# A change to a kernel

A Trainium2 kernel in raw Bass. Each change is traced through the code before it is run; then its result is given, and at the end why.

## The inputs

From the reference program:

~~~python
kernel_name = 'mk_decoder_preln_d2_seqx_r8_70d41b'
~~~

The reference program's inputs, by name, type and shape:

~~~text
x: float32 [64, 128, 128]
ctx_1024: float32 [64, 77, 128]
mask_BxS2_ik0: int32 [64, 77]
L0_attn_w_qkv: float32 [384, 128]
L0_attn_b_qkv: float32 [384]
L0_attn_w_out: float32 [128, 128]
L0_attn_b_out: float32 [128]
L0_xattn_ln_g: float32 [128]
L0_xattn_ln_b: float32 [128]
L0_xattn_Wq: float32 [128, 1024]
L0_xattn_Wkv: float32 [128, 2048]
L0_xattn_Wm: float32 [128, 1024]
L0_xattn_Wo: float32 [1024, 128]
L0_xattn_bo: float32 [128]
L0_ffn_router_w: float32 [8, 128]
L0_ffn_w1: float32 [8, 128, 512]
L0_ffn_b1: float32 [8, 512]
L0_ffn_w2: float32 [8, 512, 128]
L0_ffn_b2: float32 [8, 128]
L1_attn_W1: float32 [128, 512]
L1_attn_b1: float32 [512]
L1_attn_W2: float32 [128, 128]
L1_attn_b2: float32 [128]
L1_attn_gamma: float32 [128]
L1_attn_beta: float32 [128]
L1_xattn_Wq: float32 [128, 128]
L1_xattn_bq: float32 [128]
L1_xattn_Wk: float32 [128, 128]
L1_xattn_bk: float32 [128]
L1_xattn_Wv: float32 [128, 128]
L1_xattn_bv: float32 [128]
L1_xattn_Wo: float32 [128, 128]
L1_xattn_bo: float32 [128]
L1_ffn_w_gate: float32 [352, 128]
L1_ffn_w_up: float32 [352, 128]
L1_ffn_w_down: float32 [128, 352]
~~~

## The kernel

This version passes the check below. Parts that the changes do not touch are left out, as marked.

~~~python
from contextlib import ExitStack
import numpy as np
import concourse.bass as bass
from concourse import mybir
F32 = mybir.dt.float32
BF16 = mybir.dt.bfloat16
I32 = mybir.dt.int32
U32 = mybir.dt.uint32
ALU = mybir.AluOpType
ACT = mybir.ActivationFunctionType
AX = mybir.AxisListType
B, S, D = 64, 128, 128
H, DH = 16, 8
NG, NU = 4, 4
CK = 77
XH, XD = 16, 64
INNER = XH * XD
NP = XH // 2
E, FF = 8, 512
CAP = -(-3 * B * S // (2 * E))
GI = 352
# ... lines 22 to 25 left out
def due(value):
    return not isinstance(value, int) or value > 0
def inside(b):
    return not isinstance(b, int) or 0 <= b < B
class Memory:
# ... lines 31 to 38 left out
    def sbuf(self, name, shape, dt=F32):
        return self.ctx.enter_context(self.nc.sbuf_tensor(f"{self.stage}_{name}", list(shape), dt))
    def psum(self, name, shape, dt=F32):
        return self.ctx.enter_context(self.nc.psum_tensor(f"{self.stage}_{name}", list(shape), dt))
    def sem(self, name):
        self.sems.append(self.nc.alloc_semaphore(f"{self.stage}_{name}"))
        return self.sems[-1]
def over_sequences(eng, step, n=B, head=2, tail=2):
    for b in range(head):
        step(b, b % 2, False)
    with eng.Fori(head // 2, (n - tail) // 2) as j:
        for r in range(2):
# ... lines 51 to 56 stand in the diff
    with eng.Fori(head // 4, (n - tail) // 4) as j:
        for r in range(4):
            step(4 * j + r, r)
    for b in range(n - tail, n):
        step(b, b % 4)
def wait_for_loads(nc, loaded, pairs):
    with nc.Block() as block:
        @block.sync
        def _(sp):
            sp.wait_ge(loaded, 16 * len(pairs))
def bcast(row, parts=128):
    return row.rearrange("(a n) -> a n", a=1).broadcast_to([parts, row.shape[0]])
class NormBuffers:
    def __init__(self, mem, name="ln"):
        self.stats = mem.sbuf(f"{name}_stats", [128, 2, 6])
# ... lines 72 to 75 left out
        self.stats_done = mem.sem(f"{name}_stats_done")
# ... lines 77 to 79 left out
        self.xn_done = mem.sem(f"{name}_xn_done")
def norm_statistics(dve, ln, x, b, p, waited=False):
    if not waited and due(b - 1):
        dve.wait_ge(ln.xn_done, b - 1)
    dve.bn_stats(ln.stats[:, p], x).then_inc(ln.stats_done, 1)
    dve.wait_ge(ln.stats_done, b + 1)
def norm_moments(dve, ln, p):
    dve.bn_aggr(ln.mv[:, p], ln.stats[:, p]).then_inc(ln.moments_done, 1)
def norm_rsqrt(pool, ln, consts, b, p):
# ... lines 89 to 94 left out
def norm_apply(dve, ln, x, b, p):
    dve.wait_ge(ln.rstd_done, b + 1)
    dve.tensor_scalar(ln.xn[:, p], x, ln.mv[:, p, 0:1], ln.rstd[:, p:p + 1], ALU.subtract, ALU.mult)\
        .then_inc(ln.xn_done, 1)
def causal_attention_weights(mem, w):
    wT = mem.sbuf("wT", [128, 5, 128])
    woT = mem.sbuf("woT", [128, 128])
    bias = mem.sbuf("bias", [128, 4])
    bv = mem.sbuf("bv", [128, 128])
    bo = mem.sbuf("bo", [128, 128])
    rope = mem.sbuf("rope", [128, 4, 128])
    mask32 = mem.sbuf("mask32", [128, NG, 128])
    own = mem.sbuf("own", [128, NU])
    loads = [(wT[:], w["a_wT"]), (woT[:], w["a_woT"]), (bias[:], w["a_bias"]),
# ... lines 109 to 111 left out
def stage_causal_attention(nc, X, w, consts, tiles, later, rest, rest_loaded):
    with ExitStack() as ctx:
        mem = Memory(nc, ctx, "a")
        wT, woT, bias, bv, bo, rope, mask32, own = tiles
        mask = mem.sbuf("mask", [128, NG, 128], BF16)
# ... lines 117 to 119 left out
        kx = mem.sbuf("kx", [128, 2, NU, 128])
        vx = mem.sbuf("vx", [128, 2, NU, 128])
        low = mem.sbuf("low", [128, NG, NU])
        sums = mem.sbuf("sums", [128, NG, NU])
        rec = mem.sbuf("rec", [128, NG, NU])
        pr = mem.sbuf("pr", [128, NG, NU, 128])
        pn = mem.sbuf("pn", [128, NG, NU, 128])
        prT = mem.sbuf("prT", [128, 2, NG, NU, 128])
        oT = mem.sbuf("oT", [128, 128])
        sc = mem.psum("sc", [128, NG, 512])
        tr = mem.psum("tr", [128, 2, 512])
        pf = mem.psum("pf", [128, 512])
        pm = mem.psum("pm", [128, 512])
        p_xT, p_v, p_y, po = pf[:, 0:128], pm[:, 0:128], pm[:, 128:256], pm[:, 256:384]
        ready = mem.sem("ready")
        xT_made, xT_copied = mem.sem("xT_made"), mem.sem("xT_copied")
        proj_made, v_made = mem.sem("proj_made"), mem.sem("v_made")
        turned, roped = mem.sem("turned"), mem.sem("roped")
        kx_made, vx_made = mem.sem("kx_made"), mem.sem("vx_made")
        scored, low_found, exped = mem.sem("scored"), mem.sem("low_found"), mem.sem("exped")
        rec_made, pn_made = mem.sem("rec_made"), mem.sem("pn_made")
        tr_made, prT_act, prT_dve = mem.sem("tr_made"), mem.sem("prT_act"), mem.sem("prT_dve")
        pv_made, oT_made = mem.sem("pv_made"), mem.sem("oT_made")
        y_made, y_added, bo_added = mem.sem("y_made"), mem.sem("y_added"), mem.sem("bo_added")
        ln = NormBuffers(mem, "ln")
        with nc.Block() as block:
            @block.sync
            def _(sp):
                for dst, src in rest:
                    sp.dma_start(dst, src).then_inc(rest_loaded, 16)
                for pairs, loaded in later:
                    for dst, src in pairs:
                        sp.dma_start(dst, src).then_inc(loaded, 16)
            @block.tensor
            def _(pe):
                def transpose_x(b, p):
                    pe.wait_ge(ln.xn_done, b + 1)
                    if due(4 * b):
                        pe.wait_ge(turned, 4 * b)
                    pe.transpose(p_xT, ln.xn[:, p], consts.ident[:]).then_inc(xT_made, 1)
                def project_qk(b):
                    pe.wait_ge(xT_copied, b + 1)
                    for n in range(4):
                        last = pe.matmul(pf[:, 128 * n:128 * n + 128], wT[:, n], xT[:], start=True, stop=True)
                    last.then_inc(proj_made, 1)
                def project_v(b):
                    pe.wait_ge(xT_copied, b + 1)
                    if due(b):
                        pe.wait_ge(vx_made, b)
                    if due(b - 1):
                        pe.wait_ge(y_added, b - 1)
                    pe.matmul(p_v, xT[:], wT[:, 4], start=True, stop=True).then_inc(v_made, 1)
                def score(b, p, half):
                    n = 4 * b + 2 * half
                    if due(n - 2):
                        pe.wait_ge(exped, n - 2)
                    pe.wait_ge(roped, b + 1)
                    pe.wait_ge(kx_made, b + 1)
# ... lines 178 to 195 left out
                def values(b, p):
# ... lines 197 to 207 left out
                def project_out(b):
                    pe.wait_ge(oT_made, b + 1)
                    pe.matmul(p_y, oT[:], woT[:], start=True, stop=True).then_inc(y_made, 1)
# ... lines 211 to 239 left out
            def _(dve):
                def statistics(b, p):
                    if due(b - 1):
                        dve.wait_ge(ln.xn_done, b - 1)
                    dve.bn_stats(ln.stats[:, p], X[:, b]).then_inc(ln.stats_done, 1)
# ... lines 245 to 276 left out
                def invert(b, g):
                    n = 4 * b + g
                    if due(n - 3):
                        dve.wait_ge(pn_made, n - 3)
                    dve.wait_ge(exped, n + 1)
                    dve.reciprocal(rec[:, g], sums[:, g]).then_inc(rec_made, 1)
                def copy_probs(b, p, g):
                    if due(b - 1):
                        dve.wait_ge(pv_made, b - 1)
                    dve.wait_ge(tr_made, 4 * b + g + 1)
                    dve.tensor_copy(prT[:, p, g].rearrange("p u k -> p (u k)"), tr[:, g % 2]).then_inc(prT_dve, 1)
                def copy_out(b):
                    if due(b):
                        dve.wait_ge(y_made, b)
                    dve.wait_ge(pv_made, b + 1)
                    dve.tensor_copy(oT[:], po).then_inc(oT_made, 1)
                def residual(b):
                    dve.wait_ge(bo_added, b + 1)
                    dve.wait_ge(y_made, b + 1)
                    dve.tensor_tensor(X[:, b], p_y, X[:, b], ALU.add).then_inc(y_added, 1)
# ... lines 297 to 365 left out
                def copy_probs(b, p, g):
                    if due(b - 1):
                        act.wait_ge(pv_made, b - 1)
                    act.wait_ge(tr_made, 4 * b + g + 1)
                    act.activation(prT[:, p, g], tr[:, g % 2].rearrange("p (u k) -> p u k", u=NU), ACT.Copy)\
                        .then_inc(prT_act, 1)
# ... lines 372 to 384 left out
                def spread_keys(b, p):
                    pool.wait_ge(roped, b + 1)
                    if due(4 * b - 4):
                        pool.wait_ge(scored, 4 * b - 4)
                    pool.tensor_tensor(kx[:, p], qk[:, p, 1].unsqueeze(1).broadcast_to([128, NU, 128]),
                                       own[:].unsqueeze(2).broadcast_to([128, NU, 128]), ALU.mult).then_inc(kx_made, 1)
# ... lines 391 to 397 left out
                def add_bias(b):
                    pool.wait_ge(ln.xn_done, b + 1)
                    pool.tensor_tensor(X[:, b], X[:, b], bo[:], ALU.add).then_inc(bo_added, 1)
# ... lines 401 to 427 left out
    bo = mem.sbuf("bo", [128, 128])
# ... lines 429 to 433 left out
    loads = [(wq[:].rearrange("p a b -> p (a b)"), w["b_wq"]),
            (wk[:].rearrange("p a b -> p (a b)"), wkv[:, 0:INNER]),
            (wv[:].rearrange("p a b -> p (a b)"), wkv[:, INNER:2 * INNER]),
            (wm[:].rearrange("p a b -> p (a b)"), w["b_wm"]),
            (wo[:], w["b_wo"].rearrange("(i p) d -> p i d", p=128)),
            (gain[:], w["b_gain"]), (bo[:], bcast(w["b_bo"])), (rwT[:], w["r_wT"]), (tri[:], w["tri"]),
            (rank[:], bcast(w["rank"])), (base[:], bcast(w["base"]))]
    return (wq, wk, wv, wm, wo, gain, bo, rwT, tri, rank, base), loads
def stage_memory_attention(nc, X, w, consts, tiles):
    KN = S + CK
    NJ = 4
    with ExitStack() as ctx:
        mem = Memory(nc, ctx, "b")
        wq, wk, wv, wm, wo, gain, bo, rwT, tri, rank, base = tiles
# ... lines 448 to 487 left out
        kT = mem.sbuf("kT", [128, 2, NP, KN])
        vt = mem.sbuf("vt", [128, 2, INNER])
        vm = mem.sbuf("vm", [128, 2, INNER])
        low = mem.sbuf("low", [128, 2, 4])
        sums = mem.sbuf("sums", [128, 2, 4])
        rec = mem.sbuf("rec", [128, 2, 4])
        pr = mem.sbuf("pr", [128, 2, 4, 256])
        pn = mem.sbuf("pn", [128, 2, 4, 256])
        prT = mem.sbuf("prT", [128, 2, 2, 2, 2, 128])
        oT = mem.sbuf("oT", [128, 2, NP, 128])
        sc = mem.psum("sc", [128, 2, 2, 512])
        tr = mem.psum("tr", [128, 512])
        pj = mem.psum("pj", [128, 2, 512])
        pm = mem.psum("pm", [128, 512])
        po, p_y = pm[:, 0:256], pm[:, 256:384]
# ... lines 503 to 505 left out
        scored, low_found, exped = mem.sem("scored"), mem.sem("low_found"), mem.sem("exped")
        rec_made, normed = mem.sem("rec_made"), mem.sem("normed")
        tr_made, prT_made = mem.sem("tr_made"), mem.sem("prT_made")
        pv_made, oT_made = mem.sem("pv_made"), mem.sem("oT_made")
        y_made, y_added, bo_added = mem.sem("y_made"), mem.sem("y_added"), mem.sem("bo_added")
        ln = NormBuffers(mem, "ln")
# ... lines 512 to 641 left out
                def project_out(b, p):
                    pe.wait_ge(oT_made, NJ * b + NJ)
                    for i in range(NP):
                        last = pe.matmul(p_y, oT[:, p, i], wo[:, i], start=i == 0, stop=i == NP - 1)
                    last.then_inc(y_made, 1)
# ... lines 647 to 725 left out
                def residual(b):
                    dve.wait_ge(bo_added, b + 1)
                    dve.wait_ge(y_made, b + 1)
                    dve.tensor_tensor(X[:, b], p_y, X[:, b], ALU.add).then_inc(y_added, 1)
# ... lines 730 to 1022 left out
                def add_bias(b):
                    pool.wait_ge(ln.xn_done, b + 1)
                    pool.tensor_tensor(X[:, b], X[:, b], bo[:], ALU.add).then_inc(bo_added, 1)
# ... lines 1026 to 1076 left out
def stage_experts(nc, X, w, consts, tiles):
    T = 4
# ... lines 1079 to 1082 left out
        mem = Memory(nc, ctx, "e")
# ... lines 1084 to 1093 left out
        py = mem.psum("py", [128, 2, 512])
        w_loaded = [mem.sem("w_loaded0"), mem.sem("w_loaded1")]
        x_loaded = [mem.sem("x_loaded0"), mem.sem("x_loaded1")]
        xT_made, xT_copied = mem.sem("xT_made"), mem.sem("xT_copied")
# ... lines 1098 to 1101 left out
        tiles = lambda t: t.rearrange("(g t p) d -> g p t d", t=T, p=128)
# ... lines 1103 to 1200 left out
                def copy_xT(j, k):
                    if due(NF * (N * j + k - 1)):
                        dve.wait_ge(h_made, NF * (N * j + k - 1))
                    dve.wait_ge(xT_made, N * j + k + 1)
                    dve.tensor_copy(xT[:, k % 2], px[:, k % 2]).then_inc(xT_copied, 1)
# ... lines 1206 to 1229 left out
    part = mem.sbuf("part", [128, 3])
    own = mem.sbuf("own", [128, NU])
    loads = [(w1[:].rearrange("p a b -> p (a b)"), w["d_w1"]), (w2[:], w["d_w2"]), (b2[:], bcast(w["d_b2"])),
            (gain[:], w["d_gain"]), (rows[:], w["d_rows"]), (ones[:], w["d_ones"]), (part[:], w["d_part"]),
            (own[:], w["d_own"])]
    return (w1, w2, b2, gain, rows, ones, part, own), loads
def stage_silu_attention(nc, X, w, consts, tiles):
# ... lines 1237 to 1239 left out
    with ExitStack() as ctx:
        mem = Memory(nc, ctx, "d")
        w1, w2, b2, gain, rows, ones, part, own = tiles
        parts = mem.sbuf("parts", [128, 3, 256], BF16)
        rest = mem.sbuf("rest", [128, 256])
        biases = mem.sbuf("biases", [128, 640], BF16)
# ... lines 1246 to 1252 left out
        vx = mem.sbuf("vx", [128, 4, NU, 128])
# ... lines 1254 to 1265 left out
        sc = mem.psum("sc", [128, NG, 512])
        pq = mem.psum("pq", [128, 512])
        po = mem.psum("po", [128, 512])
        px = mem.psum("px", [128, 512])
        pz = mem.psum("pz", [128, 512])
        p_v, p_qku, p_z, p_y = pq[:, 0:128], pq[:, 128:512], pz[:, 0:128], pz[:, 128:256]
# ... lines 1272 to 1277 left out
        eps_added, rstd_done, xn_done = mem.sem("eps_added"), mem.sem("rstd_done"), mem.sem("xn_done")
        xT_made, xT_copied, proj_made = mem.sem("xT_made"), mem.sem("xT_copied"), mem.sem("proj_made")
        qk_acted, vx_made, qx_made = mem.sem("qk_acted"), mem.sem("vx_made"), mem.sem("qx_made")
        scored, at_made, pv_made = mem.sem("scored"), mem.sem("at_made"), mem.sem("pv_made")
        zT_made, y_made = mem.sem("zT_made"), mem.sem("y_made")
        const_added, y_added = mem.sem("const_added"), mem.sem("y_added")
        steps = dict(n=B + 2, head=4, tail=10)
        with nc.Block() as block:
            @block.tensor
            def _(pe):
                def transpose_x(b, p):
                    pe.wait_ge(xn_done, b + 1)
                    if due(b):
                        pe.wait_ge(xT_copied, b)
                    pe.transpose(px[:, 0:128], xn[:, p], consts.ident[:]).then_inc(xT_made, 1)
# ... lines 1293 to 1348 left out
            def _(act):
                def copy_xT(b, p):
                    if due(b - 1):
                        act.wait_ge(proj_made, b - 1)
                    act.wait_ge(xT_made, b + 1)
                    act.activation(xT[:, p], px[:, 0:128], ACT.Copy).then_inc(xT_copied, 1)
# ... lines 1355 to 1360 left out
                def spread_values(b, r):
# ... lines 1362 to 1392 left out
            def _(dve):
# ... lines 1394 to 1400 left out
                def statistics(b, p):
                    dve.bn_stats(x_stats[:, p], X[:, b]).then_inc(x_seen, 1)
# ... lines 1403 to 1411 left out
                def spread_queries(b, r):
                    if due(b - 1):
                        dve.wait_ge(scored, b - 1)
                    dve.wait_ge(qk_acted, b + 1)
                    dve.tensor_tensor(qx[:, r % 2], qku[:, r, 0].unsqueeze(1).broadcast_to([128, NU, 128]),
                                      own[:].unsqueeze(2).broadcast_to([128, NU, 128]), ALU.mult).then_inc(qx_made, 1)
                def gate_z(b, r):
                    if due(b):
                        dve.wait_ge(y_made, b)
                    dve.wait_ge(pv_made, b + 1)
                    dve.scalar_tensor_tensor(out=zT[:], in0=po[:, 0:128], scalar=1.0 / S, in1=qku[:, r, 2],
                                             op0=ALU.mult, op1=ALU.mult).then_inc(zT_made, 1)
                def residual(b, p):
                    dve.wait_ge(const_added, b + 1)
                    dve.wait_ge(rstd_done, b + 7)
                    dve.scalar_tensor_tensor(out=X[:, b], in0=p_y, scalar=rstd[:, p, 1:2], in1=X[:, b],
                                             op0=ALU.mult, op1=ALU.add).then_inc(y_added, 1)
# ... lines 1429 to 1481 left out
                dve.memset(vx[:], 0.0).then_inc(zeroed, 1)
                dve.wait_ge(zeroed, 1)
                for b in range(AHEAD):
                    dve.wait_ge(early_fetched[b], 16)
                    dve.scalar_tensor_tensor(out=X[:, b], in0=early[:, b], scalar=consts.gate[:, b:b + 1],
                                             in1=X[:, b], op0=ALU.mult, op1=ALU.add).then_inc(combined, 1)
                    if b < LEAD:
# ... lines 1489 to 1491 left out
                        statistics(b, b % 2)
# ... lines 1493 to 1498 left out
            def _(pool):
                def add_const(b):
                    pool.wait_ge(xn_done, b + 1)
                    pool.tensor_tensor(X[:, b], X[:, b], const[:], ALU.add).then_inc(const_added, 1)
                def fetch(b, dst, offset, sem):
                    pool.indirect_dma_start(out=dst, out_offset=None, in_=answers,
                                            in_offset=bass.IndirectOffsetOnAxis(ap=offset, axis=0),
                                            bounds_check=E * CAP - 1, oob_is_err=False).then_inc(sem, 16)
                def invert(n, p):
                    pool.wait_ge(moments_done, n + 1)
                    pool.tensor_tensor(var_eps[:, p], mv[:, p, :, 1], consts.eps[:].broadcast_to([128, 2]), ALU.add)\
                        .then_inc(eps_added, 1)
                    pool.wait_ge(eps_added, n + 1)
                    pool.tensor_tensor(rstd[:, p], var_eps[:, p], consts.minus_half[:].broadcast_to([128, 2]), ALU.pow)\
                        .then_inc(rstd_done, 1)
                def step(b, r):
# ... lines 1515 to 1522 left out
                    if inside(b + 4) or inside(b - 2):
                        invert(b + 4, r % 2)
# ... lines 1525 to 1527 left out
                    fetch(b, got[:, b % 4], consts.get_slot[:, b:b + 1], fetched[b % 4])
                for b in range(LEAD):
                    invert(b, b % 2)
                pool.wait_ge(prepared, 10)
                over_fours(pool, step, **steps)
def context_attention_weights(mem, w):
    wT = mem.sbuf("wT", [128, 3, 128])
    woT = mem.sbuf("woT", [128, 128])
# ... lines 1536 to 1552 stand in the diff
        cT = mem.sbuf("cT", [128, 2, CK])
# ... lines 1554 to 1574 stand in the diff
        proj_made, v_made = mem.sem("proj_made"), mem.sem("v_made")
# ... lines 1576 to 1584 stand in the diff
        with nc.Block() as block:
            @block.sync
            def _(sp):
                def step(b, p, last):
                    if due(b - 1):
                        sp.wait_ge(v_made, b - 1)
                    sp.dma_start(cT[:, p], w["ctxT"][b]).then_inc(c_loaded[p], 16)
                over_sequences(sp, step)
            @block.tensor
            def _(pe):
                def transpose_x(b, p):
                    pe.wait_ge(ln.xn_done, b + 1)
                    if due(2 * b):
                        pe.wait_ge(qk_made, 2 * b)
                    pe.transpose(p_xT, ln.xn[:, p], consts.ident[:]).then_inc(xT_made, 1)
                def project_qk(b, p):
                    pe.wait_ge(c_loaded[p], 8 * b + 16 if p == 0 else 8 * b + 8)
                    pe.wait_ge(xT_copied, b + 1)
                    pe.matmul(pf[:, 0:128], wT[:, 0], xT[:], start=True, stop=True)
                    pe.matmul(pf[:, 128:128 + CK], wT[:, 1], cT[:, p], start=True, stop=True).then_inc(proj_made, 1)
# ... lines 1605 to 1786 stand in the diff
                    if due(b):
# ... lines 1788 to 1868 stand in the diff
class Fp4Buffers:
    def __init__(self, mem, name, v, t, power=None):
        n, nb = v.shape[1], t.shape[1]
        self.v, self.t = v, t
        self.on_act = power is None
        self.n = 5 if self.on_act else 6
        self.scale = mem.sbuf(f"{name}_scale", [128, 2, nb])
        self.power = mem.sbuf(f"{name}_power", [128, n])[:] if self.on_act else power
# ... lines 1877 to 1887 left out
def per_block(t):
    return t.unsqueeze(2).broadcast_to([t.shape[0], t.shape[1], QB])
def fp4_step(dve, f, x, b, p, k):
# ... lines 1891 to 1896 left out
    if k == 1:
        if due(b - 1):
            dve.wait_ge(f.q_done, b - 1)
        op = dve.tensor_scalar(f.scale[:, p], f.t, 1.0 / 6.0, 1e-12, ALU.mult, ALU.max)
    if k == 2:
        op = dve.reciprocal(f.t, f.scale[:, p])
    if k == 3:
        if due(b):
            dve.wait_ge(f.sum_done, b)
        op = dve.tensor_tensor(blocks(f.v), blocks(x), per_block(f.t), ALU.mult)
# ... lines 1907 to 1910 left out
    if k == 5:
        if due(b - 1):
            dve.wait_ge(f.round_done, b - 1)
        op = dve.tensor_scalar(f.magic[:, p], f.power, 1.0, FP4_MAGIC, ALU.max, ALU.mult)
    op.then_inc(f.steps, 1)
def fp4_magic(act, f, consts, b, p):
# ... lines 1917 to 1922 left out
    act.activation(f.magic[:, p], f.magic[:, p], ACT.Identity, bias=consts.magic[:, 1:2]).then_inc(f.magic_done, 1)
# ... lines 1924 to 1932 left out
def fp4_round(eng, f, b, p, q_read):
    if due(b):
        eng.wait_ge(f.q_done, b)
    eng.wait_ge(f.sum_done, b + 1)
    eng.tensor_tensor(f.rounded[:], f.sum[:, p], f.magic[:, p], ALU.subtract).then_inc(f.round_done, 1)
    if due(b - 1):
        eng.wait_ge(q_read, b - 1)
    eng.wait_ge(f.round_done, b + 1)
    eng.tensor_tensor(blocks(f.q[:, p]), blocks(f.rounded[:]), per_block(f.scale[:, p]), ALU.mult)\
        .then_inc(f.q_done, 1)
def fp4_weights_raw(mem, w):
    raw = mem.sbuf("raw", [128, 3, 3 * 128])
    loads = [(raw[:, 2, 0:GI], w["g_down"])]
# ... lines 1946 to 1948 left out
def stage_fp4_ffn(nc, X, w, consts, tiles):
    with ExitStack() as ctx:
        mem = Memory(nc, ctx, "g")
        wT = mem.sbuf("wT", [128, 2, GI])
# ... lines 1953 to 1960 left out
        pm, ph = pt[:, 384:512], pt[:, 0:384]
        pg = mem.psum("pg", [128, 512])
        pu = mem.psum("pu", [128, 2, 512])
        py = mem.psum("py", [128, 512])
# ... lines 1965 to 1967 left out
        xT_made, xT_copied = mem.sem("xT_made"), mem.sem("xT_copied")
        gu_made, gated_done, h_done = mem.sem("gu_made"), mem.sem("gated_done"), mem.sem("h_done")
        hT_made, hT_copied = mem.sem("hT_made"), mem.sem("hT_copied")
        y_made, y_added, stored = mem.sem("y_made"), mem.sem("y_added"), mem.sem("stored")
# ... lines 1972 to 1975 left out
        ln = NormBuffers(mem, "ln")
# ... lines 1977 to 1980 left out
        with nc.Block() as block:
            @block.sync
            def _(sp):
                rows = w["out"].rearrange("b t d -> t b d")
                for n in range(B // 8):
                    sp.wait_ge(y_added, 8 * n + 8)
# ... lines 1987 to 2021 left out
                def step(b, p, last):
                    if inside(b + 1):
                        up(b + 1, 1 - p)
                    if inside(b - 1):
                        down(b - 1, 1 - p)
# ... lines 2027 to 2030 left out
            def _(act):
                def normalise(b, p):
# ... lines 2033 to 2035 left out
                    act.activation(ln.xn[:, p], X[:, b], ACT.Identity, bias=shift[:, p:p + 1],
                                   scale=ln.rstd[:, p:p + 1]).then_inc(ln.xn_done, 1)
                def copy_xT(b):
                    if due(b):
                        act.wait_ge(gu_made, b)
                    act.wait_ge(xT_made, b + 1)
                    act.activation(xT[:], pm, ACT.Copy).then_inc(xT_copied, 1)
# ... lines 2043 to 2077 left out
                def residual(b):
                    dve.wait_ge(y_made, b + 1)
                    dve.tensor_tensor(X[:, b], py[:, 0:128], X[:, b], ALU.add).then_inc(y_added, 1)
# ... lines 2081 to 2150 left out
    pf = mem.psum("pf", [128, 512])
    fp4 = Fp4Buffers(mem, "w", pf[:, 0:NW], pf[:, NW:NW + NW // QB])
    pt = mem.psum("pt", [128, 2, 512])
    made, copied = mem.sem("made"), mem.sem("copied")
# ... lines 2155 to 2184 left out
        self.ident = mem.sbuf("ident", [128, 128])
        self.ident_bf = mem.sbuf("ident_bf", [128, 128], BF16)
# ... lines 2187 to 2198 left out
        mem = Memory(nc, ctx, "all")
        w = w | {n: nc.dram_tensor(n, (E * CAP, D), F32, kind="Internal").ap() for n in ("scratch_x", "scratch_y")}
        X = mem.sbuf("X", [128, B, D])
        consts = Consts(mem)
# ... lines 2203 to 2211 left out
        loads, rest = [eighths[0], (consts.ident[:], w["ident"])], eighths[1:]
# ... lines 2213 to 2232 left out
        stage_causal_attention(nc, X, w, consts, first[1], [(pairs, loaded) for _, _, pairs, loaded in later],
                               rest, rest_loaded)
        for stage, tiles, pairs, loaded in later:
# ... lines 2236 to 2243 left out
    head = feature // DH
# ... lines 2245 to 2255 left out
    scale = -1.0 / np.sqrt(DH)
# ... lines 2257 to 2303 left out
~~~

## The check

Each version is built for the chip and then run in the instruction-level simulator with its race detector on. The run must end, and the outputs must be finite and agree with the reference within bounds. A version can fail by a data race, a semaphore race, a deadlock, NaN or inf, wrong values, a read of memory that it has not written, or a refusal by the build. The simulator fills memory that was never written with NaN and refuses most reads of bytes that still belong to an earlier tile. The race detector takes semaphore waits and drains, with what follows from them, as order. Queue order serves between TensorE's matmuls and transposes, except in the row-tile case below; on another engine it does not order a compute instruction's write after an earlier compute instruction's read, whatever the distance. It also counts as data races, when nothing orders them, two engines on one PSUM bank and 32-partition quadrant, reads included; two matmuls from different row tiles of one tiling mode into one bank and quadrant; and two Pool instructions in which different Q7 cores both read or both write the same 16 partitions, the cores being counted from each operand's start partition. A wait on an engine's compute instruction covers its earlier compute instructions. Most reads of SBUF or PSUM bytes last written under another tensor's name are refused, padding included.

## Change 1, to the kernel above

~~~diff
--- before.py
+++ after.py
@@ -51,6 +51,14 @@
             step(2 * j + r, r, False)
     for b in range(n - tail, n):
         step(b, b % 2, b == n - 1)
+def over_sequences_and_ends(eng, step, before, after, head=2, tail=6):
+    for b in range(-before, head):
+        step(b, b % 2)
+    with eng.Fori(head // 2, (B - tail) // 2) as j:
+        for r in range(2):
+            step(2 * j + r, r)
+    for b in range(B - tail, B + after):
+        step(b, b % 2)
 def over_fours(eng, step, n, head, tail):
     for b in range(head):
         step(b, b % 4)
@@ -1536,17 +1544,17 @@
     bias = mem.sbuf("bias", [128, 2])
     bv = mem.sbuf("bv", [128, 128])
     bo = mem.sbuf("bo", [128, 128])
-    hsel = mem.sbuf("hsel", [128, H])
+    own = mem.sbuf("own", [128, NU])
     mask = mem.sbuf("mask", [128, B, CK], I32)
     loads = [(wT[:], w["f_wT"]), (woT[:], w["f_woT"]), (bias[:], w["f_bias"]), (bv[:], bcast(w["f_bv"])),
-            (bo[:], bcast(w["f_bo"])), (hsel[:], w["hsel"]),
+            (bo[:], bcast(w["f_bo"])), (own[:], w["d_own"]),
             (mask[:].rearrange("p b k -> p (b k)"), bcast(w["mask"].rearrange("b k -> (b k)")))]
-    return (wT, woT, bias, bv, bo, hsel, mask), loads
+    return (wT, woT, bias, bv, bo, own, mask), loads
 def stage_context_attention(nc, X, w, consts, tiles):
     KP = 96
     with ExitStack() as ctx:
         mem = Memory(nc, ctx, "f")
-        wT, woT, bias, bv, bo, hsel, mask = tiles
+        wT, woT, bias, bv, bo, own, mask = tiles
         allowed = mem.sbuf("allowed", [128, B, CK])
         valid = mem.sbuf("valid", [128, B])
         neg = mem.sbuf("neg", [128, 2, CK], BF16)
@@ -1554,21 +1562,21 @@
         xT = mem.sbuf("xT", [128, 128])
         qT = mem.sbuf("qT", [128, 2, 128])
         kT = mem.sbuf("kT", [128, 2, CK])
-        kx = mem.sbuf("kx", [128, 2, NU, NG, CK])
+        kx = mem.sbuf("kx", [128, 2, NU, CK])
+        part = mem.sbuf("part", [128, 128], BF16)
         vx = mem.sbuf("vx", [128, 2, NU, 128])
-        low = mem.sbuf("low", [128, 2, NG])
-        sums = mem.sbuf("sums", [128, 2, NG])
-        rec = mem.sbuf("rec", [128, 2, NG])
-        pr = mem.sbuf("pr", [128, 2, NG, CK])
-        pn = mem.sbuf("pn", [128, 2, NG, KP])
-        prT = mem.sbuf("prT", [128, 2, NG, 128])
+        low = mem.sbuf("low", [128, NG, NU])
+        sums = mem.sbuf("sums", [128, NG, NU])
+        rec = mem.sbuf("rec", [128, NG, NU])
+        pr = mem.sbuf("pr", [128, NG, NU, CK])
+        pn = mem.sbuf("pn", [128, NG, NU, KP])
+        prT = mem.sbuf("prT", [128, 2, NG, NU, 128])
         oT = mem.sbuf("oT", [128, 128])
-        sc = mem.psum("sc", [128, 2, 512])
+        sc = mem.psum("sc", [128, NG, 512])
         tr = mem.psum("tr", [128, 2, 512])
-        po = mem.psum("po", [128, 512])
         pf = mem.psum("pf", [128, 512])
         pm = mem.psum("pm", [128, 512])
-        p_xT, p_v, p_y = pf[:, 256:384], pm[0:CK, 0:128], pm[:, 128:256]
+        p_xT, p_v, p_y, po = pf[:, 256:384], pm[0:CK, 0:128], pm[:, 128:256], pm[:, 256:384]
         ready, found_valid = mem.sem("ready"), mem.sem("found_valid")
         c_loaded = [mem.sem("c_loaded0"), mem.sem("c_loaded1")]
         xT_made, xT_copied = mem.sem("xT_made"), mem.sem("xT_copied")
@@ -1576,9 +1584,8 @@
         neg_made, qk_made = mem.sem("neg_made"), mem.sem("qk_made")
         kx_made, vx_made = mem.sem("kx_made"), mem.sem("vx_made")
         scored, low_found, exped = mem.sem("scored"), mem.sem("low_found"), mem.sem("exped")
-        rec_made = mem.sem("rec_made")
-        pn_even, pn_odd = mem.sem("pn_even"), mem.sem("pn_odd")
-        tr_made, prT_made = mem.sem("tr_made"), mem.sem("prT_made")
+        rec_made, pn_made = mem.sem("rec_made"), mem.sem("pn_made")
+        tr_made, prT_act, prT_dve = mem.sem("tr_made"), mem.sem("prT_act"), mem.sem("prT_dve")
         pv_made, oT_made = mem.sem("pv_made"), mem.sem("oT_made")
         y_made, y_added, bo_added = mem.sem("y_made"), mem.sem("y_added"), mem.sem("bo_added")
         ln = NormBuffers(mem, "ln")
@@ -1605,182 +1612,171 @@
                 def project_v(b, p):
                     if due(b):
                         pe.wait_ge(vx_made, b)
-                    if due(b - 2):
-                        pe.wait_ge(y_added, b - 2)
+                    if due(b - 1):
+                        pe.wait_ge(y_added, b - 1)
                     pe.matmul(p_v, cT[:, p], wT[:, 2], start=True, stop=True).then_inc(v_made, 1)
-                def score(b, p, u):
-                    n = 4 * b + u
-                    if due(n - 1):
-                        pe.wait_ge(exped, n - 1)
+                def score(b, p, half):
+                    n = 4 * b + 2 * half
+                    if due(n - 2):
+                        pe.wait_ge(exped, n - 2)
                     pe.wait_ge(neg_made, b + 1)
                     pe.wait_ge(qk_made, 2 * b + 2)
-                    pe.wait_ge(kx_made, n + 1)
-                    dst = sc[:, u % 2, 0:NG * CK]
-                    pe.matmul(dst, consts.ident_bf[:], neg[:, p].unsqueeze(1).broadcast_to([128, NG, CK]),
-                              start=True, stop=False)
-                    pe.matmul(dst, qT[:, p], kx[:, p, u], start=False, stop=True).then_inc(scored, 1)
-                def transposes(b, p, u):
-                    n = 4 * b + u
-                    if u % 2:
-                        pe.wait_ge(pn_odd, 2 * b + u // 2 + 1)
-                    else:
-                        pe.wait_ge(pn_even, 2 * b + u // 2 + 1)
-                    if due(n - 1):
-                        pe.wait_ge(prT_made, n - 1)
-                    for g in range(NG):
-                        last = pe.transpose(tr[0:KP, u % 2, 128 * g:128 * g + 128], pn[:, u % 2, g], consts.ident[:])
+                    pe.wait_ge(kx_made, b + 1)
+                    for g in (2 * half, 2 * half + 1):
+                        q = slice(32 * g, 32 * g + 32)
+                        pe.matmul(sc[:, g, 0:NU * CK], part[q], neg[q, p].unsqueeze(1).broadcast_to([32, NU, CK]),
+                                  start=True, stop=False, tile_position=(32 * g, 0))
+                    for g in (2 * half, 2 * half + 1):
+                        q = slice(32 * g, 32 * g + 32)
+                        last = pe.matmul(sc[:, g, 0:NU * CK], qT[q, p], kx[q, p].rearrange("p u k -> p (u k)"),
+                                         start=False, stop=True, tile_position=(32 * g, 0))
+                    last.then_inc(scored, 2)
+                def transposes(b, g):
+                    copied = prT_dve if g % 2 else prT_act
+                    pe.wait_ge(pn_made, 4 * b + g + 1)
+                    if due(2 * b + g // 2):
+                        pe.wait_ge(copied, 2 * b + g // 2)
+                    for u in range(NU):
+                        last = pe.transpose(tr[0:KP, g % 2, 128 * u:128 * u + 128], pn[:, g, u], consts.ident[:])
                     last.then_inc(tr_made, 1)
-                def values(b, p, u):
-                    pe.wait_ge(prT_made, 4 * b + u + 1)
-                    if u == 0:
-                        pe.wait_ge(vx_made, b + 1)
-                        if due(b):
-                            pe.wait_ge(oT_made, b)
-                    for g in range(NG):
-                        q = slice(32 * g, 32 * g + 32)
-                        last = pe.matmul(po[q, 0:128], vx[0:KP, p, u, q], prT[0:KP, u % 2, g],
-                                         start=u == 0, stop=u == NU - 1, tile_position=(0, 32 * g))
+                def values(b, p):
+                    pe.wait_ge(prT_act, 2 * b + 2)
+                    pe.wait_ge(prT_dve, 2 * b + 2)
+                    pe.wait_ge(vx_made, b + 2 if inside(b + 1) else b + 1)
+                    if due(b):
+                        pe.wait_ge(oT_made, b)
+                    for u in range(NU):
+                        for g in range(NG):
+                            q = slice(32 * g, 32 * g + 32)
+                            last = pe.matmul(po[q], vx[0:KP, p, u, q], prT[0:KP, p, g, u],
+                                             start=u == 0, stop=u == NU - 1, tile_position=(0, 32 * g))
                     last.then_inc(pv_made, 1)
                 def project_out(b):
                     pe.wait_ge(oT_made, b + 1)
-                    pe.wait_ge(vx_made, b + 3 if not isinstance(b, int) else min(b + 3, B))
                     pe.matmul(p_y, oT[:], woT[:], start=True, stop=True).then_inc(y_made, 1)
-                def step(b, p, last):
+                def step(b, p):
                     if inside(b + 1):
                         project_v(b + 1, 1 - p)
-                    for u in range(NU):
-                        transposes(b, p, u)
-                        if u == 0:
-                            score(b, p, 3)
-                        elif inside(b + 1):
-                            score(b + 1, 1 - p, u - 1)
-                        if u == 1 and inside(b + 2):
-                            transpose_x(b + 2, p)
-                        if u == 2 and inside(b - 1):
-                            project_out(b - 1)
-                        if u == 2 and inside(b + 2):
-                            project_qk(b + 2, p)
-                        if u > 0:
-                            values(b, p, u - 1)
-                        elif inside(b - 1):
-                            values(b - 1, 1 - p, NU - 1)
-                    if last:
-                        values(b, p, NU - 1)
+                    if inside(b):
+                        transposes(b, 2)
+                    if inside(b + 2):
+                        project_qk(b + 2, p)
+                    if inside(b):
+                        transposes(b, 3)
+                    if inside(b + 1):
+                        score(b + 1, 1 - p, 1)
+                    if inside(b):
+                        values(b, p)
+                    if inside(b + 1):
+                        transposes(b + 1, 0)
+                    if inside(b + 3):
+                        transpose_x(b + 3, 1 - p)
+                    if inside(b):
                         project_out(b)
-                pe.wait_ge(ready, 3)
-                transpose_x(0, 0)
-                project_qk(0, 0)
-                project_v(0, 0)
-                transpose_x(1, 1)
-                project_qk(1, 1)
-                for u in range(3):
-                    score(0, 0, u)
-                over_sequences(pe, step, tail=4)
+                    if inside(b + 2):
+                        score(b + 2, p, 0)
+                    if inside(b + 1):
+                        transposes(b + 1, 1)
+                pe.wait_ge(ready, 4)
+                over_sequences_and_ends(pe, step, 3, 0)
             @block.vector
             def _(dve):
-                def biases(b, p):
+                def statistics(b, p):
+                    if due(b - 1):
+                        dve.wait_ge(ln.xn_done, b - 1)
+                    dve.bn_stats(ln.stats[:, p], X[:, b]).then_inc(ln.stats_done, 1)
+                def scale_q(b, p):
                     if due(4 * b - 4):
                         dve.wait_ge(scored, 4 * b - 4)
                     dve.tensor_scalar(neg[:, p], allowed[:, b], 0.5, -NEG, ALU.is_lt, ALU.mult).then_inc(neg_made, 1)
                     dve.wait_ge(proj_made, b + 1)
                     dve.tensor_scalar(qT[:, p], pf[:, 0:128], bias[:, 0:1], -DH ** -0.5, ALU.add, ALU.mult)\
                         .then_inc(qk_made, 1)
-                    if due(4 * b - 4):
-                        dve.wait_ge(kx_made, 4 * b - 4)
+                def bias_k(b, p):
+                    if due(b - 1):
+                        dve.wait_ge(kx_made, b - 1)
                     dve.tensor_scalar(kT[:, p], pf[:, 128:128 + CK], bias[:, 1:2], None, ALU.add).then_inc(qk_made, 1)
                 def spread_values(b, p):
                     dve.wait_ge(v_made, b + 1)
-                    if due(4 * b - 4):
-                        dve.wait_ge(pv_made, 4 * b - 4)
+                    if due(b - 1):
+                        dve.wait_ge(pv_made, b - 1)
                     out = vx[0:CK, p].rearrange("p u (g v d) -> p u v g d", v=NU, d=DH)
                     pick = lambda t: t.rearrange("p (g u d) -> p u g d", u=NU, d=DH)
                     for u in range(NU):
                         op = dve.tensor_tensor(out[:, u, u], pick(p_v)[:, u], pick(bv[0:CK])[:, u], ALU.add)
                     op.then_inc(vx_made, 1)
-                def lowest(b, u):
-                    n = 4 * b + u
-                    if due(n - 1):
-                        dve.wait_ge(exped, n - 1)
-                    dve.wait_ge(scored, n + 1)
-                    dve.tensor_reduce(low[:, u % 2], sc[:, u % 2, 0:NG * CK].rearrange("p (g k) -> p g k", g=NG),
+                def lowest(b, g):
+                    n = 4 * b + g
+                    if due(n - 3):
+                        dve.wait_ge(exped, n - 3)
+                    dve.wait_ge(scored, n - g % 2 + 2)
+                    dve.tensor_reduce(low[:, g], sc[:, g, 0:NU * CK].rearrange("p (u k) -> p u k", u=NU),
                                       AX.X, ALU.min).then_inc(low_found, 1)
-                def invert(b, u):
-                    n = 4 * b + u
-                    if due(2 * b + u // 2):
-                        if u % 2:
-                            dve.wait_ge(pn_odd, 2 * b + u // 2)
-                        else:
-                            dve.wait_ge(pn_even, 2 * b + u // 2)
+                def invert(b, g):
+                    n = 4 * b + g
+                    if due(n - 3):
+                        dve.wait_ge(pn_made, n - 3)
                     dve.wait_ge(exped, n + 1)
-                    dve.reciprocal(rec[:, u % 2], sums[:, u % 2]).then_inc(rec_made, 1)
-                def divide_odd(b, u):
-                    n = 4 * b + u
-                    if due(n - 1):
-                        dve.wait_ge(tr_made, n - 1)
-                    dve.wait_ge(rec_made, n + 1)
-                    dve.tensor_tensor(pn[:, 1, :, 0:CK], pr[:, 1],
-                                      rec[:, 1].unsqueeze(2).broadcast_to([128, NG, CK]), ALU.mult)\
-                        .then_inc(pn_odd, 1)
+                    dve.reciprocal(rec[:, g], sums[:, g]).then_inc(rec_made, 1)
+                def copy_odd(b, p, g):
+                    if due(b - 1):
+                        dve.wait_ge(pv_made, b - 1)
+                    dve.wait_ge(tr_made, 4 * b + g + 1)
+                    dve.tensor_copy(prT[0:KP, p, g].rearrange("p u k -> p (u k)"), tr[0:KP, g % 2]).then_inc(prT_dve, 1)
                 def copy_out(b):
                     if due(b):
                         dve.wait_ge(y_made, b)
-                    dve.wait_ge(pv_made, 4 * b + 4)
-                    dve.tensor_scalar(oT[:], po[:, 0:128], valid[:, bass.ds(b, 1)], None, ALU.mult).then_inc(oT_made, 1)
+                    dve.wait_ge(pv_made, b + 1)
+                    dve.tensor_scalar(oT[:], po, valid[:, bass.ds(b, 1)], None, ALU.mult).then_inc(oT_made, 1)
                 def residual(b):
                     dve.wait_ge(bo_added, b + 1)
                     dve.wait_ge(y_made, b + 1)
                     dve.tensor_tensor(X[:, b], p_y, X[:, b], ALU.add).then_inc(y_added, 1)
-                def step(b, p, last):
-                    invert(b, 1)
-                    divide_odd(b, 1)
-                    lowest(b, 3)
+                def step(b, p):
+                    if inside(b):
+                        spread_values(b, p)
+                        lowest(b, 1)
+                    if inside(b - 1):
+                        copy_odd(b - 1, 1 - p, 3)
+                    if inside(b):
+                        invert(b, 0)
+                    if inside(b + 1):
+                        scale_q(b + 1, 1 - p)
+                    if inside(b):
+                        lowest(b, 2)
+                    if inside(b + 1):
+                        bias_k(b + 1, 1 - p)
+                    if inside(b):
+                        lowest(b, 3)
                     if inside(b - 1):
                         copy_out(b - 1)
-                    invert(b, 2)
-                    if inside(b + 3):
-                        norm_statistics(dve, ln, X[:, b + 3], b + 3, 1 - p)
+                    if inside(b):
+                        invert(b, 1)
+                    if inside(b + 5):
+                        statistics(b + 5, 1 - p)
+                    if inside(b):
+                        invert(b, 2)
+                    if inside(b + 4):
+                        dve.wait_ge(xT_made, b + 3) if due(b + 3) else None
+                        norm_apply(dve, ln, X[:, b + 4], b + 4, p)
+                    if inside(b + 5):
+                        norm_moments(dve, ln, 1 - p)
+                    if inside(b - 1):
+                        residual(b - 1)
+                    if inside(b):
+                        invert(b, 3)
                     if inside(b + 1):
                         lowest(b + 1, 0)
-                        spread_values(b + 1, 1 - p)
-                    if inside(b + 3):
-                        norm_moments(dve, ln, 1 - p)
-                    invert(b, 3)
-                    divide_odd(b, 3)
-                    if inside(b + 1):
-                        lowest(b + 1, 1)
-                    if inside(b - 1):
-                        residual(b - 1)
-                    if inside(b + 2):
-                        biases(b + 2, p)
-                    if inside(b + 1):
-                        invert(b + 1, 0)
-                        lowest(b + 1, 2)
-                    if inside(b + 3):
-                        dve.wait_ge(xT_made, b + 2)
-                        norm_apply(dve, ln, X[:, b + 3], b + 3, 1 - p)
-                    if last:
-                        copy_out(b)
-                        residual(b)
+                    if inside(b):
+                        copy_odd(b, p, 1)
                 dve.memset(vx[:], 0.0).then_inc(ready, 1)
+                dve.memset(part[:], 1.0 / 32).then_inc(ready, 1)
                 dve.memset(pn[:], 0.0).then_inc(ready, 1)
                 dve.tensor_scalar(allowed[:], mask[:], 0.0, None, ALU.not_equal).then_inc(ready, 1)
-                dve.wait_ge(ready, 3)
+                dve.wait_ge(ready, 4)
                 dve.tensor_reduce(valid[:], allowed[:], AX.X, ALU.max).then_inc(found_valid, 1)
                 dve.wait_ge(found_valid, 1)
-                for b in (0, 1, 2):
-                    norm_statistics(dve, ln, X[:, b], b, b % 2)
-                    norm_moments(dve, ln, b % 2)
-                    if due(b - 1):
-                        dve.wait_ge(xT_made, b - 1)
-                    norm_apply(dve, ln, X[:, b], b, b % 2)
-                biases(0, 0)
-                spread_values(0, 0)
-                biases(1, 1)
-                for u in range(3):
-                    lowest(0, u)
-                    if u == 0:
-                        invert(0, 0)
-                over_sequences(dve, step, tail=4)
+                over_sequences_and_ends(dve, step, 5, 1)
             @block.scalar
             def _(act):
                 def copy_xT(b):
@@ -1788,81 +1784,66 @@
                         act.wait_ge(proj_made, b)
                     act.wait_ge(xT_made, b + 1)
                     act.activation(xT[:], p_xT, ACT.Copy).then_inc(xT_copied, 1)
-                def exponentials(b, u):
-                    n = 4 * b + u
-                    if due(2 * b + u // 2):
-                        if u % 2:
-                            act.wait_ge(pn_odd, 2 * b + u // 2)
-                        else:
-                            act.wait_ge(pn_even, 2 * b + u // 2)
+                def exponentials(b, g):
+                    n = 4 * b + g
+                    if due(n - 3):
+                        act.wait_ge(pn_made, n - 3)
                     act.wait_ge(low_found, n + 1)
-                    for g in range(NG):
-                        op = act.activation(pr[:, u % 2, g], sc[:, u % 2, CK * g:CK * g + CK], ACT.Exp,
-                                            bias=low[:, u % 2, g:g + 1], scale=-1.0,
-                                            accum_out=sums[:, u % 2, g:g + 1])
+                    for u in range(NU):
+                        op = act.activation(pr[:, g, u], sc[:, g, CK * u:CK * u + CK], ACT.Exp,
+                                            bias=low[:, g, u:u + 1], scale=-1.0, accum_out=sums[:, g, u:u + 1])
                     op.then_inc(exped, 1)
-                def copy_probs(b, u):
-                    if due(4 * b + u - 1):
-                        act.wait_ge(pv_made, 4 * b + u - 1)
-                    act.wait_ge(tr_made, 4 * b + u + 1)
-                    act.activation(prT[0:KP, u % 2], tr[0:KP, u % 2].rearrange("p (g k) -> p g k", g=NG),
-                                   ACT.Copy).then_inc(prT_made, 1)
-                def step(b, p, last):
-                    for u in range(NU):
-                        if u < 2:
-                            exponentials(b, u + 2)
-                        elif inside(b + 1):
-                            exponentials(b + 1, u - 2)
-                        copy_probs(b, u)
-                        if u == 1 and inside(b + 2):
-                            copy_xT(b + 2)
-                act.wait_ge(ready, 3)
-                copy_xT(0)
-                copy_xT(1)
-                exponentials(0, 0)
-                exponentials(0, 1)
-                over_sequences(act, step, tail=4)
+                def copy_even(b, p, g):
+                    if due(b - 1):
+                        act.wait_ge(pv_made, b - 1)
+                    act.wait_ge(tr_made, 4 * b + g + 1)
+                    act.activation(prT[0:KP, p, g], tr[0:KP, g % 2].rearrange("p (u k) -> p u k", u=NU), ACT.Copy)\
+                        .then_inc(prT_act, 1)
+                def step(b, p):
+                    if inside(b - 1):
+                        copy_even(b - 1, 1 - p, 0)
+                    if inside(b + 1):
+                        copy_xT(b + 1)
+                    if inside(b):
+                        exponentials(b, 0)
+                    if inside(b - 1):
+                        copy_even(b - 1, 1 - p, 2)
+                    if inside(b):
+                        for g in range(1, NG):
+                            exponentials(b, g)
+                act.wait_ge(ready, 4)
+                over_sequences_and_ends(act, step, 1, 1)
             @block.gpsimd
             def _(pool):
-                def spread_keys(b, p, u):
+                def spread_keys(b, p):
                     pool.wait_ge(qk_made, 2 * b + 2)
-                    if due(4 * b - 8 + u + 1):
-                        pool.wait_ge(scored, 4 * b - 8 + u + 1)
-                    pool.tensor_tensor(kx[:, p, u], kT[:, p].unsqueeze(1).broadcast_to([128, NG, CK]),
-                                       hsel[:, NG * u:NG * u + NG].unsqueeze(2).broadcast_to([128, NG, CK]),
-                                       ALU.mult).then_inc(kx_made, 1)
-                def divide_even(b, u):
-                    n = 4 * b + u
-                    if due(n - 1):
-                        pool.wait_ge(tr_made, n - 1)
+                    if due(4 * b - 4):
+                        pool.wait_ge(scored, 4 * b - 4)
+                    pool.tensor_tensor(kx[:, p], kT[:, p].unsqueeze(1).broadcast_to([128, NU, CK]),
+                                       own[:].unsqueeze(2).broadcast_to([128, NU, CK]), ALU.mult).then_inc(kx_made, 1)
+                def divide(b, g):
+                    n = 4 * b + g
+                    if due(n - 3):
+                        pool.wait_ge(tr_made, n - 3)
                     pool.wait_ge(rec_made, n + 1)
-                    pool.tensor_tensor(pn[:, 0, :, 0:CK], pr[:, 0],
-                                       rec[:, 0].unsqueeze(2).broadcast_to([128, NG, CK]), ALU.mult)\
-                        .then_inc(pn_even, 1)
+                    pool.tensor_tensor(pn[:, g, :, 0:CK], pr[:, g], rec[:, g].unsqueeze(2).broadcast_to([128, NU, CK]),
+                                       ALU.mult).then_inc(pn_made, 1)
                 def add_bias(b):
                     pool.wait_ge(ln.xn_done, b + 1)
                     pool.tensor_tensor(X[:, b], X[:, b], bo[:], ALU.add).then_inc(bo_added, 1)
-                def step(b, p, last):
+                def step(b, p):
+                    if inside(b + 4):
+                        add_bias(b + 4)
+                    if inside(b + 5):
+                        norm_rsqrt(pool, ln, consts, b + 5, 1 - p)
                     if inside(b + 1):
-                        spread_keys(b + 1, 1 - p, 1)
-                    add_bias(b)
-                    divide_even(b, 2)
+                        divide(b + 1, 0)
+                    if inside(b + 2):
+                        spread_keys(b + 2, p)
                     if inside(b + 1):
-                        spread_keys(b + 1, 1 - p, 2)
-                    if inside(b + 3):
-                        norm_rsqrt(pool, ln, consts, b + 3, 1 - p)
-                    if inside(b + 1):
-                        spread_keys(b + 1, 1 - p, 3)
-                        divide_even(b + 1, 0)
-                    if inside(b + 2):
-                        spread_keys(b + 2, p, 0)
-                for b in (0, 1, 2):
-                    norm_rsqrt(pool, ln, consts, b, b % 2)
-                for u in range(NU):
-                    spread_keys(0, 0, u)
-                spread_keys(1, 1, 0)
-                divide_even(0, 0)
-                over_sequences(pool, step, tail=4)
+                        for g in range(1, NG):
+                            divide(b + 1, g)
+                over_sequences_and_ends(pool, step, 5, 0)
 FP4_SHRINK = 1.0 - 2.0 ** -24
 FP4_MAGIC = 1.5 * 2.0 ** 22
 EXPONENT_BITS = 0x7F800000
~~~

### Trace

1. Hunks in order.
- `over_sequences_and_ends`: new driver. Static steps run from `-before` to 1, then a loop over pairs 2..57, then static 58 to `B + after - 1`.
- Weights: `hsel` becomes `own` [128, NU], loaded from `w["d_own"]`.
- Buffers: `kx` shrinks, `part` (bf16) is new, `low/sums/rec/pr/pn/prT` are indexed by g. `sc` takes 4 banks and `po` moves into `pm`.
- Semaphores: `pn_made`, `prT_act` and `prT_dve` replace `pn_even`, `pn_odd` and `prT_made`.
- PE: score by row tiles in halves, transposes per g, one `values` per b, new step.
- DVE: a local `statistics`, `scale_q`, `bias_k`, new step; the hand-written prologue that used `norm_statistics` is gone.
- ACT and Pool: exponentials, copies and divides per g, new steps.

2. PSUM space: `sc` 4 + `tr` 2 + `pf` 1 + `pm` 1 = 8 banks of 2 KiB. The Trainium skill (PSUM) gives 8 per partition, so it fits exactly. A score row uses 4*77 = 308 columns and `po` uses columns 256:384 of `pm`. Both stay in one bank.

3. Do the score row tiles collide? `part[q]`, `neg[q, p]`, `qT[q, p]` and `kx[q, p]` start at partition 32g, matching `tile_position=(32 * g, 0)`. Each g writes its own bank `sc[:, g]`, so different row tiles never share a bank. The bias matmul sums 32 * (1/32) * neg = neg, because the mask is broadcast over partitions. `part` is written by a memset that counts toward `ready`, and PE waits `ready` 4. This is sound.

4. Reuse of `sc`: `score(b, p, half)` waits `exped` n-2. For b=1, half 0: n=4, exped 2, so exp(0,0) and exp(0,1) have finished reading banks 0 and 1. Half 1: exped 4 covers banks 2 and 3. `lowest(1,1)` waits 5-1+2 = 6, which is score(1) half 0; `lowest(1,2)` waits 8, half 1. ACT starts after `low_found`. The three engines on a bank take turns.

5. Does the shared `pm` bank collide? `project_v(b+1)` waits `vx_made` b+1 and `y_added` b, so spread_values(b), copy_out(b-1) and residual(b-1) are over. `values(b)` waits `vx_made` b+2, so the DVE read of p_v(b+1) is over, and also `oT_made` b. `project_out(b)` waits `oT_made` b+1, so copy_out(b) is over. At b=63 the wait drops to `b + 1` = 64, the total number of increments. The DVE reads wait `v_made`, `pv_made` and `y_made`. In `values` the four g groups of `po` lie in four quadrants, so `start` at u=0 clears only its own. No collision remains.

6. `pf`: `transpose_x(b)` waits `qk_made` 2b, `copy_xT` waits `xT_made`, `project_qk` waits `xT_copied`, and the DVE reads wait `proj_made`. It is a closed ring. `tr`: bank 0 is read only by ACT, bank 1 only by DVE. `transposes(b, 2)` waits `prT_act` 2b+1, which is copy_even(b,0). That is the right count.

7. Can the steps deadlock? In PE step b, transposes(b+1,0) needs divide(b+1,0), which needs invert(b+1,0) in DVE step b+1. Ahead of that on DVE are spread_values(b+1), whose project_v(b+1) opens PE step b, and copy_odd(b,3), whose transposes(b,3) comes earlier in PE step b. `transpose_x(b+3)` needs bias_k(b+2), which needs lowest(b+1,2), fed by score(b+1,1) earlier in PE step b, and project_qk(b+2), also earlier. `values(b)` needs copy_even(b,2) in ACT step b+1, behind exp(b+1,0), fed by lowest(b+1,0) in DVE step b. Pool step b waits norm_apply(b+4) and norm_moments(b+5) in DVE step b. No cycle appears.

8. Other reuses. `kx` waits `scored` 4b-4, the end of score(b-2). `pn[:, g]` waits `tr_made` n-3, so transpose n-4 is over. `pr` and `rec` wait `pn_made` n-3. `prT` waits `pv_made` b-1. `kT` waits `kx_made` b-1. `xn` at norm_apply(b+4) waits `xT_made` b+3, so transpose_x(b+2), the slot's old reader, is over. The pads of `pn` and the rows of `vx` past 77 come from memsets behind `ready` 4.

9. The DVE normalisation chain. The local `statistics` is

`dve.bn_stats(ln.stats[:, p], X[:, b]).then_inc(ln.stats_done, 1)`

with only a wait on `xn_done` in front. The helper `norm_statistics` ends with `dve.wait_ge(ln.stats_done, b + 1)`; the local one does not. `norm_moments` is `dve.bn_aggr(ln.mv[:, p], ln.stats[:, p])` with no wait inside. The removed prologue and step used `norm_statistics`, so that wait left with them. Does any new line replace it? No printed line in the new DVE step waits on `stats_done`.

10. First trip, b=-5, p=1: of all the conditions only `inside(b + 5)` holds. DVE issues `statistics(0, 0)` and then `norm_moments(dve, ln, 0)` at once. bn_aggr reads `ln.stats[:, 0]`, just written by the instruction directly in front, with no wait and no other DVE operation between. At b=-4 statistics(1), norm_apply(0), norm_moments(1) follow; norm_apply's `rstd_done` 1 descends from moments(0), older than bn_stats(1).

11. Middle trip, b=10: statistics(15), invert(10,2), norm_apply(14), norm_moments(15). invert waits `exped` 43, from exp(10,2), which descends from lowest(10,2), issued before bn_stats(15). norm_apply waits `rstd_done` 15, descending from moments(14) in step 9. `xT_made` 13 descends from older work too. None is an order after bn_stats(15). Here at least two DVE operations intervene; in the first trip none does.

12. Does DVE queue order close it? The Trainium skill (VectorE) states that its DRAIN does not make a same-engine read-after-write safe without a semaphore. It reports that one intervening operation removes the staleness measured there, but step 10 has not even that. The causal stage's `statistics` has the same body, but its step lies among left-out lines, so nothing follows from it.

13. Forecast: banks, counts and operands hold and no cycle shows. The fault is the unordered write by bn_stats and read by bn_aggr of `ln.stats[:, 0]`, present on every schedule at the first DVE step and met before anything else. A data race is expected; the remaining doubt is whether the detector counts this adjacent read-after-write on one engine.

Verdict before the run: it fails with a data race (chance of passing: 17 in 100).

### Result

The version failed with a data race.

~~~text
RaceCondition: Single-core race (core 0)
READ(f_ln_stats) without proper synchronization with prior op WRITE(f_ln_stats) which is DVE instruction #5616, but this READ is only synchronized with DVE instructions through #5615.
Prior Instruction I-10597 : DVE BNStats wait:S[f_found_valid]>=1 out=[dt.float32@f_ln_stats_set:[[12, 128], [1, 6]]] in=[dt.float32@all_X_set:[[8192, 128], [1, 128]]]  update:S[f_ln_stats_done]++1
Current Instruction I-10598 : DVE BNStatsAggregate out=[dt.float32@f_ln_mean_var_set:[[4, 128], [1, 2]]] in=[dt.float32@f_ln_stats_set:[[12, 128], [1, 6]]]  update:S[f_ln_moments_done]++1
~~~

## Trying a fix

Steps 9 and 10 found this fault. The READ is `bn_aggr` (I-10598), synchronised only through DVE #5615; the WRITE is `bn_stats` (I-10597, #5616) on `f_ln_stats`. The repair has to supply the lost `stats_done` wait in front of `norm_moments`, with count b + 6 for sequence b + 5.

~~~diff
--- before.py
+++ after.py
@@ -1761,4 +1761,5 @@
                         norm_apply(dve, ln, X[:, b + 4], b + 4, p)
                     if inside(b + 5):
+                        dve.wait_ge(ln.stats_done, b + 6)
                         norm_moments(dve, ln, 1 - p)
                     if inside(b - 1):
~~~

The wait counts 1 at b=-5 and 64 at b=58, exactly the increments of `bn_stats` issued before it, so it orders each `bn_aggr` and cannot deadlock. Later increments come after the wait on the same engine. It takes no memory. The first race stopped the run at the start of `stage_context_attention`, so a second fault could still show; the recounted waits of the other rings hold, which leaves mainly left-out lines and values as risk. Chance of passing: 88 in 100.

The patched version passed the check.

The run confirms that one wait in front of `norm_moments` is enough for the check; the patched version was not run on a chip. It cures the fault and keeps the whole change. DVE is held only until the `bn_stats` of the same step is complete, and the operations between the two still stand ahead of the wait. The printed lines show no other place to mend; the causal stage's step is left out.

## Why change 1 failed

The deciding rule is in the check's wording: semaphore waits and drains, with what follows from them, make order, and queue order serves between TensorE's matmuls and transposes, except between different row tiles of one tiling mode in one bank and quadrant. The message shows that DVE queue order does not serve for this read after a write. Before the change, the wait that ends `norm_statistics` protected the read in `norm_moments`.

The Trainium skill on VectorE agrees for the chip, as step 12 has it. The stale VectorE reads it reports are of a `tensor_reduce` statistic used as the next operation's scalar and of the tail of a tile just written. Harm to the first sequence is likely by analogy (not run); later steps have other DVE operations in between.

The trace in hindsight. The forecast of a data race was right, and by the real cause. Steps 9 and 10 decided it, and both hold. Recounted: `exped` 43, `rstd_done` 15 and `xT_made` 13 at b=10, `prT_act` 2b+1 and 8 PSUM banks all hold. The result settles the doubt left in step 13: the detector does count an adjacent read-after-write on one engine. The patched version supports the closures in steps 2 to 8, since it adds one DVE wait and passes. Step 12 rightly drew nothing from the causal stage's left-out step.

To carry over. When a helper that ends in a semaphore wait is replaced by a local copy of its instruction, check that this wait, or another wait or drain that covers the write, still stands before the next reader, even when that reader is on the same engine's queue (between TensorE's matmuls and transposes queue order serves, except between different row tiles of one tiling mode in one bank and quadrant). Look first at the first step, where conditions can remove every operation in between.
